# Causal score tiles of attention: matmul issue order, mask matmuls, row-maximum reductions and their semaphore counts

A Trainium2 kernel in raw Bass, reviewed for correctness before it was run.

## The reference

~~~python
import numpy as np
import jax
import jax.numpy as jnp
def _softmax(x, axis=-1):
    return jax.nn.softmax(x, axis=axis)
def _gelu(x):
    return jax.nn.gelu(x, approximate=True)
def _silu(x):
    return jax.nn.silu(x)
def _sigmoid(x):
    return jax.nn.sigmoid(x)
def _layernorm(x, axis=-1, eps=1e-05):
    m = jnp.mean(x, axis=axis, keepdims=True)
    v = jnp.var(x, axis=axis, keepdims=True)
    return (x - m) / jnp.sqrt(v + eps)
def _scatter_add(tgt, idx, src, axis=0):
    return tgt.at[idx].add(src)
def _segment_sum(src, seg, n):
    return jax.ops.segment_sum(src, seg, n)
kernel_name = 'mk_prb_d1_jaxref_r4_178328'
def setup_inputs(seed: int=0):
    np.random.seed(seed)
    _w = jnp.asarray
    def _L0_attn_setup():
        import jax, jax.numpy as jnp
        import numpy as np
        B, T, C = (64, 64, 256)
        N_HEAD, HEAD_SIZE, KV_RANK = (16, 64, 128)
        BLOCK_SIZE = 64
        key = jax.random.key(seed)
        ks = jax.random.split(key, 5)
        HD = N_HEAD * HEAD_SIZE
        def init(k, shape):
            fan_in = shape[0]
            bound = 1.0 / np.sqrt(fan_in)
            return jax.random.uniform(k, shape, jnp.float32, -bound, bound)
        return {'x': jax.random.normal(ks[0], (B, T, C), jnp.float32), 'w_kv_down': init(ks[1], (C, KV_RANK)), 'w_kv_up': init(ks[2], (KV_RANK, 2 * HD)), 'w_q': init(ks[3], (C, HD)), 'w_out': init(ks[4], (HD, C))}
    _L0_attn_in = _L0_attn_setup()
    def _L0_ffn_setup():
        import jax, jax.numpy as jnp
        import numpy as np
        H = 256
        I = 128
        E = 8
        K = 2
        SI = I * 2
        B, S = (2, 256)
        def _mlp(x, gw, uw, dw):
            return jax.nn.silu(x @ gw.T) * (x @ uw.T) @ dw.T
        key = jax.random.key(seed)
        ks = jax.random.split(key, 9)
        s = 0.02
        return {'x': jax.random.normal(ks[0], (B, S, H), jnp.float32), 'gate_w': jax.random.normal(ks[1], (E, H), jnp.float32) * s, 'lb_bias': jnp.zeros((E,), jnp.float32), 'expert_gate_w': jax.random.normal(ks[2], (E, I, H), jnp.float32) * s, 'expert_up_w': jax.random.normal(ks[3], (E, I, H), jnp.float32) * s, 'expert_down_w': jax.random.normal(ks[4], (E, H, I), jnp.float32) * s, 'shared_gate_w': jax.random.normal(ks[5], (SI, H), jnp.float32) * s, 'shared_up_w': jax.random.normal(ks[6], (SI, H), jnp.float32) * s, 'shared_down_w': jax.random.normal(ks[7], (H, SI), jnp.float32) * s}
    _L0_ffn_in = _L0_ffn_setup()
    _d = {'L0_attn_x': _L0_attn_in['x'], 'L0_attn_w_kv_down': _L0_attn_in['w_kv_down'], 'L0_attn_w_kv_up': _L0_attn_in['w_kv_up'], 'L0_attn_w_q': _L0_attn_in['w_q'], 'L0_attn_w_out': _L0_attn_in['w_out'], 'L0_ffn_gate_w': _L0_ffn_in['gate_w'], 'L0_ffn_lb_bias': _L0_ffn_in['lb_bias'], 'L0_ffn_expert_gate_w': _L0_ffn_in['expert_gate_w'], 'L0_ffn_expert_up_w': _L0_ffn_in['expert_up_w'], 'L0_ffn_expert_down_w': _L0_ffn_in['expert_down_w'], 'L0_ffn_shared_gate_w': _L0_ffn_in['shared_gate_w'], 'L0_ffn_shared_up_w': _L0_ffn_in['shared_up_w'], 'L0_ffn_shared_down_w': _L0_ffn_in['shared_down_w']}
    _x0 = _d['L0_attn_x']
    _d['L0_attn_x'] = jax.random.normal(jax.random.fold_in(jax.random.key(seed), 1), (8, 512, 256), dtype=_x0.dtype)
    del _x0
    return _d
def reference(L0_attn_x, L0_attn_w_kv_down, L0_attn_w_kv_up, L0_attn_w_q, L0_attn_w_out, L0_ffn_gate_w, L0_ffn_lb_bias, L0_ffn_expert_gate_w, L0_ffn_expert_up_w, L0_ffn_expert_down_w, L0_ffn_shared_gate_w, L0_ffn_shared_up_w, L0_ffn_shared_down_w):
    def _L0_attn_ref(x, w_kv_down, w_kv_up, w_q, w_out):
        import jax, jax.numpy as jnp
        import numpy as np
        B, T, C = (64, 64, 256)
        N_HEAD, HEAD_SIZE, KV_RANK = (16, 64, 128)
        BLOCK_SIZE = 64
        Bx, Tx, Cx = x.shape
        HD = N_HEAD * HEAD_SIZE
        latent_kv = x @ w_kv_down
        kv = latent_kv @ w_kv_up
        k, v = (kv[..., :HD], kv[..., HD:])
        k = k.reshape(Bx, Tx, N_HEAD, HEAD_SIZE)
        v = v.reshape(Bx, Tx, N_HEAD, HEAD_SIZE)
        q = (x @ w_q).reshape(Bx, Tx, N_HEAD, HEAD_SIZE)
        scale = HEAD_SIZE ** (-0.5)
        att = jnp.einsum('bqhd,bkhd->bhqk', q, k) * scale
        causal = jnp.tril(jnp.ones((Tx, Tx), dtype=bool))
        att = jnp.where(causal, att, -jnp.inf)
        att = jax.nn.softmax(att, axis=-1)
        y = jnp.einsum('bhqk,bkhd->bqhd', att, v)
        y = y.reshape(Bx, Tx, HD)
        return y @ w_out
    def _L0_ffn_ref(x, gate_w, lb_bias, expert_gate_w, expert_up_w, expert_down_w, shared_gate_w, shared_up_w, shared_down_w):
        import jax, jax.numpy as jnp
        import numpy as np
        H = 256
        I = 128
        E = 8
        K = 2
        SI = I * 2
        B, S = (2, 256)
        def _mlp(x, gw, uw, dw):
            return jax.nn.silu(x @ gw.T) * (x @ uw.T) @ dw.T
        b, s, h = x.shape
        xf = x.reshape(-1, h)
        logits = xf @ gate_w.T + lb_bias
        scores = jax.nn.sigmoid(logits.astype(jnp.float32))
        topw, topi = jax.lax.top_k(scores, K)
        topw = (topw / (topw.sum(-1, keepdims=True) + 1e-08)).astype(x.dtype)
        out = jnp.zeros_like(xf)
        for e in range(E):
            m = topi == e
            sel = m.any(axis=-1)
            cnt = m.sum()
            wmean = (topw * m).sum() / jnp.maximum(cnt, 1).astype(topw.dtype)
            y = _mlp(xf, expert_gate_w[e], expert_up_w[e], expert_down_w[e])
            out = out + jnp.where(sel[:, None], y * wmean, jnp.zeros((), x.dtype))
        out = out.reshape(b, s, h)
        out = out + _mlp(x, shared_gate_w, shared_up_w, shared_down_w)
        return out
    x = L0_attn_x
    xn = _layernorm(x, axis=-1)
    x = x + _L0_attn_ref(xn, L0_attn_w_kv_down, L0_attn_w_kv_up, L0_attn_w_q, L0_attn_w_out) + _L0_ffn_ref(xn, L0_ffn_gate_w, L0_ffn_lb_bias, L0_ffn_expert_gate_w, L0_ffn_expert_up_w, L0_ffn_expert_down_w, L0_ffn_shared_gate_w, L0_ffn_shared_up_w, L0_ffn_shared_down_w)
    return x
_drawn_inputs = setup_inputs
def setup_inputs(seed=0):
    import zlib
    import numpy as np
    out = dict(_drawn_inputs(seed))
    spreads = {'L0_ffn_lb_bias': (0.0, 0.8)}
    factors = {'L0_attn_w_q': 32.606,
     'L0_ffn_gate_w': 7.838,
     'L0_ffn_expert_gate_w': 6.781,
     'L0_ffn_expert_up_w': 6.696,
     'L0_ffn_expert_down_w': 6.707,
     'L0_ffn_shared_gate_w': 3.38,
     'L0_ffn_shared_up_w': 3.345,
     'L0_ffn_shared_down_w': 3.349,
     'L0_attn_w_kv_down': 4.183,
     'L0_attn_w_kv_up': 3.732,
     'L0_attn_w_out': 3.748}
    for name, (base, spread) in spreads.items():
        noise = np.random.default_rng([zlib.crc32(name.encode()), seed]).standard_normal(out[name].shape)
        drawn = base * np.exp(spread * noise) if base else spread * noise
        out[name] = jnp.asarray(drawn.astype(out[name].dtype))
    for name, factor in factors.items():
        out[name] = (out[name] * factor).astype(out[name].dtype)
    return out
~~~

## The kernel before

This version passed the check below.

Parts that the change does not touch are left out, as marked.

~~~python
from contextlib import ExitStack
import concourse.bass as bass
from concourse import mybir
F32 = mybir.dt.float32
F32R = mybir.dt.float32r
BF16 = mybir.dt.bfloat16
U32 = mybir.dt.uint32
ALU = mybir.AluOpType
ACT = mybir.ActivationFunctionType
AX = mybir.AxisListType
NBATCH = 8
T = 512
C = 256
NH = 16
NE = 8
NW = NE + 2
EPS = 1e-5
MB = 512
NBLK = 23
TOKENS = NBATCH * T
NHT = NBATCH * NH
PT_AT = [0, 512, 1152, 1024]
PT_Z = 896
PT_W = 1408
P_AT = [0, 128, 384, 768]
SPLIT_ORDER = [NE, NE + 1] + list(range(NE))
ROUTE_SUMS = 23
ROUTE_GAP = 12
ROUTE_OPS = 60
LAG = {"exp": 2, "pt": 3, "ya": 2, "y": 5, "yh": 7, "yl": 8, "q": 2, "k": 1, "v": 3, "sg": 2, "h": 0, "hh": 4, "hl":
       8, "bt": 2, "rr": 3, "rb": 9, "max": 0, "pth": 0, "yb": 1}
AT = {"query": (0.3, 1.3), "key": (2.3, 2.6), "value": (1.7, 3.0), "out_part": (4.0, 1.3), "stats": -3.7, "scale":
      -2.9, "rows": -1.3, "first": 53.0, "last": 177.0, "split": 0.9, "shared0": 19.0}
HELD = {"scores": 3, "transposes": 4, "attend": 4, "query": 3, "key": 4, "value": 3, "gate_up": 4, "out_part": 1,
        "down": 2, "recip_rows": 1, "block_rows": 4}
TAKERS = ("norm_rows", "gate_logits", "gate_columns", "latent", "query", "key", "value", "out_part", "gate_up", "down",
# ... lines 37 to 45 left out
def work_order():
# ... lines 47 to 84 left out
    for i in range(3):
        at(17.5, "ring_load", i)
    first_block, last_block = AT["first"], AT["last"]
    plan = [((32 * b + 9) if b else AT["shared0"], [("s", b, 0), ("s", b, 1)]) for b in range(NBATCH)]
    plan += [(first_block + j * (last_block - first_block) / (NBLK - 1), [("r", j)]) for j in range(NBLK)]
    plan.sort(key=lambda x: x[0])
    now = 0
    for start, group in plan:
        k0 = len(items)
        groups.append((k0, len(group)))
        for item in group:
            now = max(now + 2.5, start)
            k = len(items)
            items.append(item + (len(groups) - 1,))
# ... lines 99 to 111 left out
    for b in range(NBATCH):
        own = b >= 5
        if not own:
            at(32 * b + 38, "store", b)
        f = max(fix_at, 32 * b + 34) if own else fix_at
        f = min(f, 2 * NHT + 4)
        fix_at = f + 8
        at(f, "rows_load", b)
        if not own:
            at(f, "aside_load", b)
        at(max(f + 4, 32 * b + 38 if own else 0), "combine", b)
    put("norm_stats", 0)
    put("split_w", "d")
# ... lines 125 to 130 left out
    def place(u, end):
# ... lines 132 to 139 left out
        if u < 0:
            tick(3)
    for P in range(min(fill) // 4, max(fill) // 4 + 1):
        end = P > NHT // 2
        if 0 <= P < NHT // 2:
            put("recip", P)
        if 0 <= P + 1 < NHT // 2:
            for j in range(2):
                put("scores", P + 1, j)
                tick()
        place(4 * P, end)
        for h in range(2):
            n = 2 * P - 1 + h
            if h:
                if 0 <= P + 1 < NHT // 2:
                    put("scores", P + 1, 2)
                    tick()
                place(4 * P + 2, end)
# ... lines 158 to 160 left out
            if 0 <= P < NHT // 2:
                for j in range(3):
                    put("transposes", n + 1, j)
                    tick()
                if not h:
                    put("recip_rows", P)
                    tick()
# ... lines 168 to 182 left out
def attention_moe_kernel(nc, x, w_q, w_kvd, w_kvu, w_out, gate_w, lb_bias, w_moe, consts, out):
    ctx = ExitStack()
    with ctx:
        def sb(name, shape, dt=F32):
            return ctx.enter_context(nc.sbuf_tensor(name, shape, dt))
        def new_sem(name):
            return ctx.enter_context(nc.semaphore("s_" + name))
        wqH = sb("wqH", [128, 2, 1024], F32R)
        wqL = sb("wqL", [128, 2, 1024], F32R)
        wkH = sb("wkH", [128, 1024], F32R)
        wkL = sb("wkL", [128, 1024], F32R)
        wvH = sb("wvH", [128, 1024], F32R)
        wvL = sb("wvL", [128, 1024], F32R)
        wdH = sb("wdH", [128, 2, 128], F32R)
        wdL = sb("wdL", [128, 2, 128], F32R)
        woH = sb("woH", [128, 8, 256], F32R)
        woL = sb("woL", [128, 8, 256], F32R)
        wr = sb("wr", [128, 3, 2, 768], F32R)
        xs = sb("xs", [128, 2, 2, 512], F32R)
        xg = sb("xg", [128, 2, 2, 512], F32R)
        lat = sb("lat", [128, 2, 512], F32R)
        vv = sb("vv", [128, 2, 4, 4, 128], F32R)
        qk = sb("qk", [128, 2, 2, 2, 512], F32R)
        pp = sb("pp", [128, 4, 1280])
        ptH = sb("ptH", [128, PT_W], F32R)
        ptL = sb("ptL", [128, PT_W], F32R)
        rb = sb("rb", [128, 512])
        yf = sb("yf", [128, 512])
        yy = sb("yy", [128, 2, 2, 512], F32R)
        acc = sb("acc", [128, 3, 4, 256])
        xr = sb("xr", [128, 4, 256])
        hf = sb("hf", [128, 2, 512])
        hh = sb("hh", [128, 3, 2, 512], F32R)
        ident = sb("ident", [128, 128])
        identb = sb("identb", [128, 2, 128], BF16)
        maskb = sb("maskb", [128, 2, 256], BF16)
        gw = sb("gw", [128, 2, 8])
        gwH = sb("gwH", [128, 2, 8], F32R)
        gwL = sb("gwL", [128, 2, 8], F32R)
        lb = sb("lb", [128, 8])
        ones = sb("ones", [128, 128])
        st = sb("st", [128, 4, 6])
        mv = sb("mv", [128, 4, 2])
        ve = sb("ve", [128, 4])
        half = sb("half", [128, 4])
        rstd = sb("rstd", [128, 4])
        nmax = sb("nmax", [128, 4, 4])
        rs = sb("rs", [128, 4, 8])
        rr = sb("rr", [128, 4, 8])
        rrT = sb("rrT", [8, 2, 128])
        lg = sb("lg", [128, 32, 8])
        kc = sb("kc", [128, 136])
        m1 = sb("m1", [128, 32])
        m2 = sb("m2", [128, 32])
        m3 = sb("m3", [128, 32])
        e1 = sb("e1", [128, 8])
        wm = sb("wm", [128, 8])
        PS = [ctx.enter_context(nc.psum_tensor(f"PS{i}", [128, 512], F32)) for i in range(8)]
        xs_d = nc.dram_tensor("xs_scratch", [NBATCH, 128, 2048], F32)
        wm_d = nc.dram_tensor("wm_scratch", [NW * 128, 1536], F32)
        xn_d = nc.dram_tensor("xn_scratch", [TOKENS, C], F32)
        id_d = nc.dram_tensor("id_scratch", [NBLK * MB, 1], F32)
        y_d = nc.dram_tensor("y_scratch", [NBLK * MB, C], F32)
        rr_d = nc.dram_tensor("rr_scratch", [4, 2, 4, 128], F32)
        part_d = nc.dram_tensor("part_scratch", [TOKENS, C], F32)
# ... lines 248 to 265 left out
        p_xt, p_lgt, p_lgc, p_tot, p_idt, p_lat, p_q, p_k, p_v = (
            new_sem("p_" + n) for n in ("xt", "lgt", "lgc", "tot", "idt", "lat", "q", "k", "v"))
        p_S, p_T, p_rb, p_PV, p_out, p_bt, p_gu, p_dn = (
            new_sem("p_" + n) for n in ("S", "T", "rb", "PV", "out", "bt", "gu", "dn"))
        a_whi, a_xth, a_lgr, a_sig, a_lat, a_q, a_k, a_v, a_exp, a_pt, a_rb, a_yb, a_yh, a_wo = (
            new_sem("a_" + n) for n in ("whi", "xth", "lgr", "sig", "lat", "q", "k", "v", "exp", "pt", "rb", "yb", "yh",
                                        "wo"))
        a_wm, a_bt, a_tanh, a_hh, a_ys = (new_sem("a_" + n) for n in ("wm", "bt", "tanh", "hh", "ys"))
        v_cst, v_wlo, v_st, v_mv, v_xn, v_xtl, v_lg, v_ro, v_tot, v_tokens, v_lat, v_q, v_k, v_v = (
            new_sem("v_" + n) for n in ("cst", "wlo", "st", "mv", "xn", "xtl", "lg", "ro", "tot", "tokens", "lat", "q",
                                        "k", "v"))
        v_max, v_pt, v_rr, v_ya, v_bt, v_sg, v_h, v_add, v_fx = (
            new_sem("v_" + n) for n in ("max", "pt", "rr", "ya", "bt", "sg", "h", "add", "fx"))
        g_cst, g_ve, g_rstd, g_xn, g_wm, g_wo, g_y, g_yl, g_hl = (
            new_sem("g_" + n) for n in ("cst", "ve", "rstd", "xn", "wm", "wo", "y", "yl", "hl"))
# ... lines 281 to 303 left out
        def last_add(b):
            return max(fixed[b, 0], fixed[b, 1])
        def split_done(i):
            q = SPLIT_ORDER.index(i)
# ... lines 308 to 310 left out
        released_by = {
            "scores": lambda P, jh: (a_exp, 8 * P + (2, 4, 5, 6, 7, 8)[jh]),
            "transposes": lambda n, j: (v_pt, 3 * n + j + 1),
            "norm_rows": lambda b, c: (v_xtl, 2 * b + c + 1),
# ... lines 315 to 332 left out
        for at_tick, t in enumerate(ticks):
            for piece in t:
                if piece[0] == "totals":
                    takers = [("totals", 0, 0), ("totals", 1, 0)]
                elif piece[0] == "scores":
                    takers = [("scores", piece[1], 2 * piece[2]), ("scores", piece[1], 2 * piece[2] + 1)]
                elif piece[0] in released_by:
                    takers = [(tuple(piece) + (0, 0))[:3]]
# ... lines 341 to 347 left out
        def bank(*piece):
            return bank_of[piece]
        def released(*piece):
            before = before_of[piece]
            if not before:
                return g_cst, 1
            return released_by[before[0]](*before[1:])
# ... lines 355 to 372 left out
        ROUTE = ["s", "w", "c0", "c1", "A", "tot", "pos", "tri"]
# ... lines 374 to 392 left out
        def out_w(c):
            s = slice(c * 1024, c * 1024 + 1024)
            return (w_out[:, s],) + tuple(a[:, :, :].rearrange("p c n -> p (c n)")[:, s] for a in (woH, woL))
        def rows128(d):
            return d.rearrange("(t p) c -> p t c", p=128)
        def tile2(g):
            return g[:, :].rearrange("p (t n) -> p t n", t=2)
        def S_tiles(j):
            return (0, 1) if j == 0 else (j + 1,)
        def exps(n, t):
            P, h = divmod(n, 2)
            return 8 * P + (1 + 2 * h, 2 + 2 * h, 5 + h, 7 + h)[t]
        def f32(a):
            return a.bitcast(F32)
        def sync_program(e):
            w = Waits(e)
            e.dma_start(x_in(0), rows128(x[0])).then_inc(d_xin[0], 16)
            e.dma_start(ident[:, :], consts[:, 0:128]).then_inc(d_ident, 16)
            e.dma_start(hf[:, 0, 0:384], consts[:, 0:384]).then_inc(d_mask, 16)
            e.dma_start(hf[0:64, 1, 0:384], consts[64:128, 0:384]).then_inc(d_mask, 16)
            e.dma_start(hf[64:128, 1, 0:384], consts[0:64, 0:384]).then_inc(d_mask, 16)
            e.dma_start(gw[:, :, :], gate_w).then_inc(d_gw, 16)
            e.dma_start(lb[:, :], lb_bias).then_inc(d_lb, 16)
# ... lines 416 to 518 left out
                        e.dma_start(rows128(out[i]), acc[:, 2, :, :]).then_inc(d_fstore, 16)
                    else:
                        e.dma_start(rows128(out[i]), acc[:, i % 2, :, :]).then_inc(d_store[i % 2], 16)
                elif kind == "w_out" and lag == 0:
                    if i:
                        w.wait_ge(g_wo, 1)
                    else:
                        w.wait_ge(v_wlo, whi_at["k"])
                    e.dma_start(acc[:, 0, :, :].rearrange("p t n -> p (t n)"), out_w(i)[0]).then_inc(d_wout, 16)
            w.wait_ge(d_fstore, 16 * 5)
            w.wait_ge(d_store[0], 16 * 4)
            w.wait_ge(d_store[1], 16 * 4)
        def tensor_program(e):
            w = Waits(e)
            def three(o, pairs, first=True, last=True):
                for i, (aH, aL, bH, bL) in enumerate(pairs):
                    e.matmul(o, aH, bH, start=first and i == 0, stop=False)
                    e.matmul(o, aH, bL, start=False, stop=False)
                    done = e.matmul(o, aL, bH, start=False, stop=last and i == len(pairs) - 1)
                return done
            for lag, kind, i, j in walk():
                if lag:
                    continue
                if kind in released_by and kind not in ("totals", "scores"):
                    g = bank(kind, i, j)
                    free = released(kind, i, j)
                if kind == "scores":
                    w.wait_ge(v_q, i + 1)
                    w.wait_ge(v_k, i + 1)
                    w.wait_ge(v_cst, 4)
                    banks = [bank(kind, i, 2 * j + h) for h in range(2)]
                    for h in range(2):
                        w.wait_ge(*released(kind, i, 2 * j + h))
                    kH, qH = qk[:, i % 2, 0, 0, :], qk[:, i % 2, 0, 1, :]
                    kL, qL = qk[:, i % 2, 1, 0, :], qk[:, i % 2, 1, 1, :]
                    for t in S_tiles(j):
                        n = max(256, 128 * (t + 1))
                        at = 256 if t == 1 else 0
                        q = slice(128 * t, 128 * t + 128)
                        for a, m, first in ((qH, kH, True), (qH, kL, False), (qL, kH, False)):
                            for h in range(2):
                                r = slice(64 * h, 64 * h + 64)
                                e.matmul(banks[h][:, at:at + n], a[r, q], m[r, 0:n], start=first, stop=False)
                        m0, mn = (at, 256) if t == 0 else (at + 128 * t, 128)
                        for u in range(2):
                            for h in range(2):
                                r = slice(64 * h, 64 * h + 64)
                                done = e.matmul(banks[h][:, m0:m0 + mn], identb[r, u, :], maskb[r, u, 0:mn], start=False,
                                                stop=u == 1)
                                if u == 1 and t == S_tiles(j)[-1]:
                                    done.then_inc(p_S, 1)
                elif kind == "transposes":
                    w.wait_ge(*free)
                    for kt, q0, at in ([(j, j, 0)] if j < 2 else [(3, 3, 0), (2, 2, 128)]):
                        for t in range(q0, 4):
                            w.wait_ge(a_exp, exps(i, t))
                            o = g[:, at + 128 * (t - q0):at + 128 * (t - q0) + 128]
                            done = e.transpose(o, pp[:, i % 4, P_AT[t] + 128 * kt:P_AT[t] + 128 * kt + 128], ident[:, :])
                    done.then_inc(p_T, 1)
                elif kind == "attend":
                    Gr = i // 4
                    w.wait_ge(v_v, 2 * Gr + 2)
                    w.wait_ge(v_pt, 3 * i + 1)
                    w.wait_ge(*free)
                    for kt in range(4):
                        w.wait_ge(v_pt, 3 * i + min(kt, 2) + 1)
                        q0, at, n = ((0, 0, 512), (128, 512, 384), (256, 1152, 256), (256, 896, 256))[kt]
                        for m in (ptH, ptL):
                            done = e.matmul(g[:, q0:q0 + n], vv[:, Gr % 2, kt, i % 4, :], m[:, at:at + n],
                                            start=kt == 0 and m is ptH, stop=kt == 3 and m is ptL)
                    done.then_inc(p_PV, 1)
                elif kind == "recip_rows":
                    w.wait_ge(v_rr, i + 1)
                    w.wait_ge(*free)
                    e.transpose(g[0:8, 0:128], rr[:, i % 4, :], ident[:, :]).then_inc(p_rb, 1)
                elif kind == "query":
                    b, p = divmod(i, 8)
                    s = slice(p * 128, p * 128 + 128)
                    w.wait_ge(*xs_ready(b))
                    w.wait_ge(v_wlo, whi_at["q1"])
# ... lines 599 to 601 left out
                elif kind == "key":
                    b, p = divmod(i, 8)
                    s = slice(p * 128, p * 128 + 128)
                    w.wait_ge(v_lat, b + 1)
                    w.wait_ge(v_wlo, whi_at["k"])
                    w.wait_ge(*free)
                    three(g[:, :], [(wkH[:, s], wkL[:, s], lat[:, 0, :], lat[:, 1, :])]).then_inc(p_k, 1)
                elif kind == "value":
                    b, g4 = divmod(i, 4)
                    s = slice(g4 * 256, g4 * 256 + 256)
                    w.wait_ge(v_lat, b + 1)
                    w.wait_ge(v_wlo, whi_at["v"])
                    w.wait_ge(*free)
                    for n in range(2):
                        t = slice((2 * j + n) * 128, (2 * j + n) * 128 + 128)
                        done = three(g[:, n * 256:n * 256 + 256], [(lat[:, 0, t], lat[:, 1, t], wvH[:, s], wvL[:, s])])
                    done.then_inc(p_v, 1)
                elif kind == "latent":
                    w.wait_ge(*xs_ready(i))
# ... lines 621 to 624 left out
                elif kind == "out_part":
# ... lines 626 to 629 left out
                    for n in range(2):
                        t = slice((2 * j + n) * 128, (2 * j + n) * 128 + 128)
                        done = three(g[:, 256 * n:256 * n + 256],
                                     [(yy[:, p, 0, t], yy[:, p, 1, t], woH[:, 2 * g4 + p, :], woL[:, 2 * g4 + p, :])
                                      for p in range(2)])
                    done.then_inc(p_out, 1)
                elif kind == "norm_rows":
                    w.wait_ge(*scaled(i))
                    w.wait_ge(d_ident, 16)
                    w.wait_ge(*free)
                    for t in range(4):
                        done = e.transpose(g[:, t * 128:t * 128 + 128], x_in(i)[:, t, j * 128:j * 128 + 128], ident[:, :])
                    done.then_inc(p_xt, 1)
                elif kind == "gate_logits":
                    w.wait_ge(v_xtl, 2 * i + 2)
                    w.wait_ge(v_cst, 2)
                    w.wait_ge(*free)
                    three(g[0:8, :], [(gwH[:, c, :], gwL[:, c, :]) + xT_part(i, c) for c in range(2)]).then_inc(p_lgt, 1)
                elif kind == "gate_columns":
                    w.wait_ge(a_lgr, i + 1)
                    w.wait_ge(*free)
                    for t in range(4):
                        done = e.transpose(g[:, 8 * t:8 * t + 8], hf[0:8, 1, 128 * t:128 * t + 128], ident[0:8, 0:8])
                    done.then_inc(p_lgc, 1)
                elif kind == "totals":
                    g, g2 = bank("totals", 0, 0), bank("totals", 1, 0)
                    w.wait_ge(v_ro, ROUTE_SUMS)
                    w.wait_ge(g_cst, 1)
                    w.wait_ge(d_tri, 16)
                    w.wait_ge(*released("totals", 0, 0))
                    w.wait_ge(*released("totals", 1, 0))
                    e.matmul(g[:, 0:256], ones[:, :], rv("A"), start=True, stop=True)
                    e.matmul(g[:, 256:512], rv("tri", 128), rv("A"), start=True, stop=True).then_inc(p_tot, 1)
                    e.matmul(g2[:, 0:8], ones[:, :], e1[:, :], start=True, stop=True).then_inc(p_tot, 1)
                elif kind == "tokens_columns":
                    w.wait_ge(d_idl, 16)
# ... lines 666 to 668 left out
                elif kind == "block_rows":
                    w.wait_ge(d_xr, 64 * i + 64)
                    w.wait_ge(*free)
                    for t in range(4):
                        done = e.transpose(g[:, t * 128:t * 128 + 128], xr[:, t, j * 128:j * 128 + 128], ident[:, :])
                    done.then_inc(p_bt, 1)
                elif kind == "gate_up":
                    item = items[i]
# ... lines 677 to 688 left out
                elif kind == "down":
# ... lines 690 to 692 left out
                    for n in range(2):
                        t = slice((2 * j + n) * 128, (2 * j + n) * 128 + 128)
                        done = three(g[:, 256 * n:256 * n + 256],
                                     [(hh[:, k % 3, 0, t], hh[:, k % 3, 1, t], wr[:, k % 3, 0, 512:768],
                                       wr[:, k % 3, 1, 512:768]) for k in range(k0, k0 + n_items)])
                    done.then_inc(p_dn, 1)
        def scalar_program(e):
            w = Waits(e)
            def copy(o, i):
                return e.activation(o, i, ACT.Copy)
            for lag, kind, i, j in walk():
# ... lines 704 to 722 left out
                elif kind == "gate_logits" and lag == 0:
                    w.wait_ge(p_lgt, i + 1)
                    if i:
                        w.wait_ge(p_lgc, i)
                    copy(hf[0:8, 1, :], bank(kind, i, j)[0:8, :]).then_inc(a_lgr, 1)
                elif kind == "routing" and lag == 0:
                    w.wait_ge(v_lg, NBATCH)
# ... lines 730 to 732 left out
                    e.activation(rv("s"), lgf, ACT.Exp, scale=-1.0).then_inc(a_sig, 1)
                elif kind == "latent" and lag == 0:
                    w.wait_ge(p_lat, i + 1)
                    if i:
                        w.wait_ge(p_k, 8 * i)
                        w.wait_ge(p_v, 8 * i)
                    copy(lat[:, 0, :], bank(kind, i, j)[:, :]).then_inc(a_lat, 1)
                elif kind == "query" and lag == 0:
                    w.wait_ge(p_q, i + 1)
                    if i >= 2:
                        w.wait_ge(p_S, 6 * (i - 1))
                    copy(qk[:, i % 2, 0, 1, :], bank(kind, i, j)[:, :]).then_inc(a_q, 1)
                elif kind == "key" and lag == 0:
                    w.wait_ge(p_k, i + 1)
                    if i >= 2:
                        w.wait_ge(p_S, 6 * (i - 1))
                    e.activation(qk[:, i % 2, 0, 0, :], bank(kind, i, j)[:, :], ACT.Copy, scale=0.125).then_inc(a_k, 1)
                elif kind == "value" and lag == 0:
                    w.wait_ge(p_v, 2 * i + j + 1)
                    if i >= 2:
                        w.wait_ge(p_PV, 4 * (i - 2) + 4)
                    copy(vv[:, i % 2, 2 * j:2 * j + 2, :, 0:64],
                         bank(kind, i, j)[:, :].rearrange("p (t h n) -> p t h n", t=2, h=4)).then_inc(a_v, 1)
                elif kind == "scores" and lag == LAG["exp"]:
                    for h in range(2):
                        g = bank(kind, i, 2 * j + h)
                        w.wait_ge(v_max, 6 * i + 2 * j + h + 1)
                        for t in S_tiles(j):
                            n = 128 * (t + 1)
                            at = 256 if t == 1 else 0
                            b = 2 * (i % 2) + h
                            if i >= 2:
                                w.wait_ge(p_T, 3 * (2 * (i - 2) + h) + min(t, 2) + 1)
                            else:
                                w.wait_ge(v_wlo, whi_at["q1"])
                            if i >= 4:
                                w.wait_ge(v_rr, i - 3)
                            e.activation(pp[:, b, P_AT[t]:P_AT[t] + n], g[:, at:at + n], ACT.Exp,
                                         bias=nmax[:, b, t:t + 1],
                                         accum_out=rs[:, i % 4, 2 * t + h:2 * t + h + 1]).then_inc(a_exp, 1)
                elif kind == "transposes" and lag == LAG["pth"]:
                    at, n = ((0, 512), (512, 384), (1024, 384))[j]
                    w.wait_ge(p_T, 3 * i + j + 1)
                    if i:
                        w.wait_ge(p_PV, i)
                    else:
                        w.wait_ge(g_cst, 4)
                    copy(ptH[:, at:at + n], bank(kind, i, j)[:, 0:n]).then_inc(a_pt, 1)
                elif kind == "recip_rows" and lag == 0:
                    w.wait_ge(p_rb, i + 1)
                    if i >= 2:
                        w.wait_ge(d_rr, 16 * i - 16)
                    copy(rrT[:, i % 2, :], bank(kind, i, j)[0:8, 0:128]).then_inc(a_rb, 1)
                elif kind == "attend" and lag == LAG["yb"]:
                    P, h = divmod(i, 2)
                    w.wait_ge(p_PV, i + 1)
                    if P:
                        w.wait_ge(g_yl, P)
                    copy(yf[64 * h:64 * h + 64, :], bank(kind, i, j)[64:128, :]).then_inc(a_yb, 1)
                elif kind == "attend" and lag == LAG["yh"] and i % 2:
                    P = i // 2
# ... lines 794 to 802 left out
                elif kind == "gate_up" and lag == 0 and j == 0:
# ... lines 804 to 806 left out
                    else:
                        w.wait_ge(p_lgc, NBATCH)
                    e.activation(hf[:, i % 2, :], bank(kind, i, j)[:, :], ACT.Tanh, scale=0.5).then_inc(a_tanh, 1)
                elif kind == "gate_up" and lag == LAG["hh"] and j == 1:
                    w.wait_ge(v_h, i + 1)
                    if i >= 3:
                        w.wait_ge(p_dn, down_done(i - 3))
                    else:
                        w.wait_ge(d_wmd[0], 16 * (NW // 2))
                        w.wait_ge(d_wmd[1], 16 * (NW // 2))
                    copy(hh[:, i % 3, 0, :], hf[:, i % 2, :]).then_inc(a_hh, 1)
                elif kind == "down" and lag == 0 and items[groups[i][0]][0] == "r":
                    b = items[groups[i][0]][1]
# ... lines 820 to 825 left out
        def route_ops(e, w):
# ... lines 827 to 840 left out
            def reduce(o, a, op):
                own()
                e.tensor_reduce(o, a, AX.X, op).then_inc(v_ro, 1)
            def recip(o):
                own()
# ... lines 846 to 861 left out
            yield
            reduce(m1[:, :], rv3("s"), ALU.max)
            yield
            for k, m in enumerate((m1, m2)):
                if k:
                    own()
                    e.scalar_tensor_tensor(rv("s"), rv("c0"), -4.0, rv("s"), ALU.mult, ALU.add).then_inc(v_ro, 1)
                    yield
                    reduce(m2[:, :], rv3("s"), ALU.max)
                    yield
                tt(rv3(f"c{k}"), rv3("s"), bm(m), ALU.is_equal)
                yield
                tt(rv3(f"c{k}"), rv3(f"c{k}"), bt(rank), ALU.mult)
                yield
                reduce(m3[:, :], rv3(f"c{k}"), ALU.max)
                yield
                tt(rv3(f"c{k}"), rv3(f"c{k}"), bm(m3), ALU.is_equal)
# ... lines 879 to 912 left out
            n_tok = rv(a_)[:, 248:256]
            ts(e1[:, :], n_tok, 1.0, None, ALU.max)
            yield
            recip(e1[:, :])
# ... lines 917 to 945 left out
                yield
            tb = rv("tot", 8 * NBLK).rearrange("p (a b) -> p a b", b=8)
            be = rv("A", NBLK)
            tt(tb, upto.unsqueeze(1).to_broadcast([128, NBLK, 8]), jc.unsqueeze(2).to_broadcast([128, NBLK, 8]), ALU.is_le)
            yield
            reduce(be, tb, ALU.add)
            yield
            ts(be, be, float(NE - 1), 128.0, ALU.min, ALU.mult)
            yield
            own()
            e.tensor_scalar(be, be, pcol, None, ALU.add).then_inc(v_ro, 1)
            yield
            cp(row_of, be)
            assert count[0] == ROUTE_OPS, count[0]
            yield
        def vector_program(e):
            w = Waits(e)
            route = route_ops(e, w)
            def low(o, a, hi):
                return e.tensor_tensor(o, a, f32(hi), ALU.subtract)
            w.wait_ge(d_gw, 16)
            e.tensor_copy(gwH[:, :, :], gw[:, :, :]).then_inc(v_cst, 1)
            w.wait_ge(v_cst, 1)
            low(gwL[:, :, :], gw[:, :, :], gwH[:, :, :]).then_inc(v_cst, 1)
            w.wait_ge(d_mask, 48)
            e.tensor_copy(identb[:, :, :], hf[:, :, 0:128]).then_inc(v_cst, 1)
            e.tensor_copy(maskb[:, :, :], hf[:, :, 128:384]).then_inc(v_cst, 1)
            for lag, kind, i, j in walk():
                if kind == "norm_stats" and lag == 0:
                    a = x_in(i)
                    w.wait_ge(d_xin[i % 2], 16 * (i // 2 + 1))
                    if i:
                        w.wait_ge(v_mv, 4 * i)
                    for t in range(4):
                        e.bn_stats(st[:, t, :], a[:, t, :]).then_inc(v_st, 1)
                    if i:
                        w.wait_ge(*scaled(i - 1))
                        w.wait_ge(g_ve, i)
                    for t in range(4):
                        w.wait_ge(v_st, 4 * i + t + 1)
                        e.bn_aggr(mv[:, t, :], st[:, t, :]).then_inc(v_mv, 1)
                elif kind == "norm_scale" and lag == 0 and i == 0:
                    a = x_in(i)
                    w.wait_ge(g_rstd, i + 1)
                    for t in range(4):
                        e.tensor_scalar(a[:, t, :], a[:, t, :], mv[:, t, 0:1], rstd[:, t:t + 1], ALU.subtract,
                                        ALU.mult).then_inc(v_xn, 1)
                elif kind == "split_w" and lag == 0:
                    raw, _, oH, oL = raw_w[i]
                    w.wait_ge(a_whi, whi_at[i])
                    low(oL, raw, oH).then_inc(v_wlo, 1)
                elif kind == "norm_rows" and lag == 1:
                    oH, oL = xT_part(i, j)
# ... lines 999 to 1017 left out
                elif kind == "tokens_columns" and lag == 0:
                    w.wait_ge(p_idt, 1)
                    w.wait_ge(v_ro, ROUTE_OPS)
                    e.tensor_copy(token_of, bank(kind, i, j)[:, 0:4 * NBLK]).then_inc(v_tokens, 1)
                elif kind == "latent" and lag == 1:
                    w.wait_ge(a_lat, i + 1)
                    low(lat[:, 1, :], bank(kind, i, j)[:, :], lat[:, 0, :]).then_inc(v_lat, 1)
                elif kind == "query" and lag == LAG["q"]:
                    w.wait_ge(a_q, i + 1)
                    low(qk[:, i % 2, 1, 1, :], bank(kind, i, j)[:, :], qk[:, i % 2, 0, 1, :]).then_inc(v_q, 1)
                elif kind == "key" and lag == LAG["k"]:
                    w.wait_ge(a_k, i + 1)
                    e.scalar_tensor_tensor(qk[:, i % 2, 1, 0, :], bank(kind, i, j)[:, :], 0.125, f32(qk[:, i % 2, 0, 0, :]),
                                           ALU.mult, ALU.subtract).then_inc(v_k, 1)
                elif kind == "value" and lag == LAG["v"]:
                    w.wait_ge(a_v, 2 * i + j + 1)
                    low(vv[:, i % 2, 2 * j:2 * j + 2, :, 64:128],
                        bank(kind, i, j)[:, :].rearrange("p (t h n) -> p t h n", t=2, h=4),
                        vv[:, i % 2, 2 * j:2 * j + 2, :, 0:64]).then_inc(v_v, 1)
                elif kind == "scores" and lag == LAG["max"]:
                    for h in range(2):
                        g = bank(kind, i, 2 * j + h)
                        b = 2 * (i % 2) + h
                        if i >= 2:
                            w.wait_ge(a_exp, exps(2 * (i - 2) + h, S_tiles(j)[-1]))
                        w.wait_ge(p_S, 6 * i + 2 * j + h + 1)
                        if j == 0:
                            e.tensor_reduce(nmax[:, b, 0:2], g[:, :].rearrange("p (t k) -> p t k", t=2), AX.X, ALU.max,
                                            negate=True).then_inc(v_max, 1)
                        else:
                            e.tensor_reduce(nmax[:, b, j + 1:j + 2], g[:, 0:128 * (j + 2)], AX.X, ALU.max,
                                            negate=True).then_inc(v_max, 1)
                elif kind == "transposes" and lag == LAG["pt"]:
                    at, n = ((0, 512), (512, 384), (1024, 384))[j]
                    w.wait_ge(a_pt, 3 * i + j + 1)
                    low(ptL[:, at:at + n], bank(kind, i, j)[:, 0:n], ptH[:, at:at + n]).then_inc(v_pt, 1)
                elif kind == "recip" and lag == 0:
                    w.wait_ge(a_exp, 8 * i + 8)
                    if i >= 4:
                        w.wait_ge(p_rb, i - 3)
                    e.reciprocal(rr[:, i % 4, :], rs[:, i % 4, :]).then_inc(v_rr, 1)
                elif kind == "attend" and lag == LAG["ya"]:
                    s = slice(64 * (i % 2), 64 * (i % 2) + 64)
                    w.wait_ge(a_yb, i + 1)
                    e.tensor_tensor(yf[s, :], bank(kind, i, j)[0:64, :], yf[s, :], ALU.add).then_inc(v_ya, 1)
                elif kind == "out_part" and lag == 0:
                    b = i // 4
                    a = acc[:, b % 2, 2 * j:2 * j + 2, :]
                    w.wait_ge(p_out, 2 * i + j + 1)
                    w.wait_ge(d_acc[b % 2], 16 * (b // 2 + 1))
                    w.wait_ge(v_add, added[kind, i, j] - 1)
                    e.tensor_tensor(a, a, tile2(bank(kind, i, j)), ALU.add).then_inc(v_add, 1)
                elif kind == "down" and lag == 0 and items[groups[i][0]][0] == "s":
                    b = items[groups[i][0]][1]
                    a = acc[:, b % 2, 2 * j:2 * j + 2, :]
                    w.wait_ge(p_dn, 2 * i + j + 1)
                    w.wait_ge(d_acc[b % 2], 16 * (b // 2 + 1))
# ... lines 1075 to 1079 left out
                elif kind == "gate_up" and lag == LAG["sg"] and j == 0:
                    t = hf[:, i % 2, :]
                    w.wait_ge(a_tanh, i + 1)
                    e.scalar_tensor_tensor(t, t, 1.0, bank(kind, i, j)[:, :], ALU.add, ALU.mult).then_inc(v_sg, 1)
                elif kind == "gate_up" and lag == LAG["h"] and j == 1:
                    t = hf[:, i % 2, :]
                    w.wait_ge(p_gu, 2 * i + 2)
                    w.wait_ge(v_sg, i + 1)
# ... lines 1088 to 1106 left out
        def gpsimd_program(e):
# ... lines 1108 to 1112 left out
            for lag, kind, i, j in walk():
# ... lines 1114 to 1177 left out
                elif kind == "gate_up" and lag == LAG["hl"] and j == 1:
# ... lines 1179 to 1181 left out
                    else:
                        w.wait_ge(d_wmd[0], 16 * (NW // 2))
                        w.wait_ge(d_wmd[1], 16 * (NW // 2))
                    e.tensor_tensor(hh[:, i % 3, 1, :], hf[:, i % 2, :], f32(hh[:, i % 3, 0, :]),
                                    ALU.subtract).then_inc(g_hl, 1)
                elif kind == "attend" and lag == LAG["y"] and i % 2:
                    P = i // 2
# ... lines 1189 to 1191 left out
                elif kind == "attend" and lag == LAG["yl"] and i % 2:
                    P = i // 2
# ... lines 1194 to 1212 left out
def kernel(**inputs):
# ... lines 1214 to 1236 left out
    arrays = {
# ... lines 1238 to 1243 left out
        "lb_bias": np.tile(a["L0_ffn_lb_bias"][None, :], (128, 1)),
# ... lines 1245 to 1247 left out
    arrays = {f"in_{k}": np.ascontiguousarray(v) for k, v in arrays.items()}
    nc = bacc.Bacc("TRN2", target_bir_lowering=False, num_devices=1)
    args = [nc.dram_tensor(k, v.shape, mybir.dt.from_np(v.dtype), kind="ExternalInput").ap() for k, v in arrays.items()]
    args.append(nc.dram_tensor("out_0", (NBATCH, T, C), F32, kind="ExternalOutput").ap())
# ... lines 1252 to 1255 left out
~~~

## The change

The change groups the score matmuls of query tiles 1 and 2 into one run on TensorE. The products of both tiles go back to back, and the mask matmuls of both follow. The mask shrinks to the 128-column diagonal block, and the matmul for the lower 64 query rows covers only columns 64 to 127, where its mask can be nonzero. VectorE now reduces each query tile over exactly the columns that are read, so `v_max` counts one step per tile and uses the same numbering as `a_exp`.

~~~diff
--- before.py
+++ after.py
@@ -214,9 +214,9 @@
         hf = sb("hf", [128, 2, 512])
         hh = sb("hh", [128, 3, 2, 512], F32R)
         ident = sb("ident", [128, 128])
         identb = sb("identb", [128, 2, 128], BF16)
-        maskb = sb("maskb", [128, 2, 256], BF16)
+        maskb = sb("maskb", [128, 2, 128], BF16)
         gw = sb("gw", [128, 2, 8])
         gwH = sb("gwH", [128, 2, 8], F32R)
         gwL = sb("gwL", [128, 2, 8], F32R)
         lb = sb("lb", [128, 8])
@@ -541,33 +541,38 @@
                     continue
                 if kind in released_by and kind not in ("totals", "scores"):
                     g = bank(kind, i, j)
                     free = released(kind, i, j)
-                if kind == "scores":
+                if kind == "scores" and j == 1:
+                    pass
+                elif kind == "scores":
                     w.wait_ge(v_q, i + 1)
                     w.wait_ge(v_k, i + 1)
                     w.wait_ge(v_cst, 4)
-                    banks = [bank(kind, i, 2 * j + h) for h in range(2)]
-                    for h in range(2):
-                        w.wait_ge(*released(kind, i, 2 * j + h))
                     kH, qH = qk[:, i % 2, 0, 0, :], qk[:, i % 2, 0, 1, :]
                     kL, qL = qk[:, i % 2, 1, 0, :], qk[:, i % 2, 1, 1, :]
-                    for t in S_tiles(j):
-                        n = max(256, 128 * (t + 1))
-                        at = 256 if t == 1 else 0
-                        q = slice(128 * t, 128 * t + 128)
-                        for a, m, first in ((qH, kH, True), (qH, kL, False), (qL, kH, False)):
+                    runs = (((0, 0, 256, 0),), ((1, 256, 256, 0), (2, 0, 384, 1))) if j == 0 else (((3, 0, 512, 2),),)
+                    for run in runs:
+                        for t, at, n, jj in run:
+                            q = slice(128 * t, 128 * t + 128)
                             for h in range(2):
-                                r = slice(64 * h, 64 * h + 64)
-                                e.matmul(banks[h][:, at:at + n], a[r, q], m[r, 0:n], start=first, stop=False)
-                        m0, mn = (at, 256) if t == 0 else (at + 128 * t, 128)
-                        for u in range(2):
-                            for h in range(2):
-                                r = slice(64 * h, 64 * h + 64)
-                                done = e.matmul(banks[h][:, m0:m0 + mn], identb[r, u, :], maskb[r, u, 0:mn], start=False,
-                                                stop=u == 1)
-                                if u == 1 and t == S_tiles(j)[-1]:
-                                    done.then_inc(p_S, 1)
+                                w.wait_ge(*released(kind, i, 2 * jj + h))
+                            for a, m, first in ((qH, kH, True), (qH, kL, False), (qL, kH, False)):
+                                for h in range(2):
+                                    r = slice(64 * h, 64 * h + 64)
+                                    e.matmul(bank(kind, i, 2 * jj + h)[:, at:at + n], a[r, q], m[r, 0:n], start=first,
+                                             stop=False)
+                        for t, at, n, jj in run:
+                            m0 = at + 128 * t
+                            for first in (True, False):
+                                for h in range(2):
+                                    r = slice(64 * h, 64 * h + 64)
+                                    c = 0 if first else 64
+                                    u = h if first else 1 - h
+                                    done = e.matmul(bank(kind, i, 2 * jj + h)[:, m0 + c:m0 + 128], identb[r, u, :],
+                                                    maskb[r, u, c:128], start=False, stop=not first)
+                                    if t and not first:
+                                        done.then_inc(p_S, 1)
                 elif kind == "transposes":
                     w.wait_ge(*free)
                     for kt, q0, at in ([(j, j, 0)] if j < 2 else [(3, 3, 0), (2, 2, 128)]):
                         for t in range(q0, 4):
@@ -755,13 +760,13 @@
                          bank(kind, i, j)[:, :].rearrange("p (t h n) -> p t h n", t=2, h=4)).then_inc(a_v, 1)
                 elif kind == "scores" and lag == LAG["exp"]:
                     for h in range(2):
                         g = bank(kind, i, 2 * j + h)
-                        w.wait_ge(v_max, 6 * i + 2 * j + h + 1)
                         for t in S_tiles(j):
                             n = 128 * (t + 1)
                             at = 256 if t == 1 else 0
                             b = 2 * (i % 2) + h
+                            w.wait_ge(v_max, exps(2 * i + h, max(t, 1)))
                             if i >= 2:
                                 w.wait_ge(p_T, 3 * (2 * (i - 2) + h) + min(t, 2) + 1)
                             else:
                                 w.wait_ge(v_wlo, whi_at["q1"])
@@ -968,9 +973,9 @@
             w.wait_ge(v_cst, 1)
             low(gwL[:, :, :], gw[:, :, :], gwH[:, :, :]).then_inc(v_cst, 1)
             w.wait_ge(d_mask, 48)
             e.tensor_copy(identb[:, :, :], hf[:, :, 0:128]).then_inc(v_cst, 1)
-            e.tensor_copy(maskb[:, :, :], hf[:, :, 128:384]).then_inc(v_cst, 1)
+            e.tensor_copy(maskb[:, :, :], hf[:, :, 128:256]).then_inc(v_cst, 1)
             for lag, kind, i, j in walk():
                 if kind == "norm_stats" and lag == 0:
                     a = x_in(i)
                     w.wait_ge(d_xin[i % 2], 16 * (i // 2 + 1))
@@ -1040,13 +1045,11 @@
                         b = 2 * (i % 2) + h
                         if i >= 2:
                             w.wait_ge(a_exp, exps(2 * (i - 2) + h, S_tiles(j)[-1]))
                         w.wait_ge(p_S, 6 * i + 2 * j + h + 1)
-                        if j == 0:
-                            e.tensor_reduce(nmax[:, b, 0:2], g[:, :].rearrange("p (t k) -> p t k", t=2), AX.X, ALU.max,
-                                            negate=True).then_inc(v_max, 1)
-                        else:
-                            e.tensor_reduce(nmax[:, b, j + 1:j + 2], g[:, 0:128 * (j + 2)], AX.X, ALU.max,
+                        for t in S_tiles(j):
+                            at = 256 if t == 1 else 0
+                            e.tensor_reduce(nmax[:, b, t:t + 1], g[:, at:at + 128 * (t + 1)], AX.X, ALU.max,
                                             negate=True).then_inc(v_max, 1)
                 elif kind == "transposes" and lag == LAG["pt"]:
                     at, n = ((0, 512), (512, 384), (1024, 384))[j]
                     w.wait_ge(a_pt, 3 * i + j + 1)
~~~

## The check

The check is the build for the chip, then a run in the instruction-level simulator with its race detector on. The run must end, and the outputs must be finite and agree with the reference within bounds. The ways it can end:

A. it passes
B. a data race: two accesses to the same memory (SBUF, PSUM or DRAM) that nothing orders, a PSUM bank conflict among them
C. a semaphore race: a wait that different increments can meet, or an increment or clear that is not ordered with a wait and can change what the wait sees
D. deadlock or hang: instructions wait on each other for ever, whether the build finds the cycle, the simulator stops, or the run times out
E. NaN or inf turns up in an output or on the way
F. wrong values: finite, but they differ from the reference by more than the check allows
G. a read of memory that was never written or still holds another tile's data, or an access out of bounds
H. the build refuses the kernel: no space, an operand or instruction that the hardware rules do not allow, or a check of the builder such as low-precision accumulation
I. the chip stops the program with an error

## The review, before the run

**Issue order and deadlock (least trusted).** PE now issues tile 2 inside piece j=0 and does nothing at j=1. In the second run it waits for `released(kind, i, 2 * jj + h)` of the j=1 banks before the tile-1 masks, which carry `p_S` 6i+1 and 6i+2. VectorE's j=0 maximum (lag 0) needs those counts. A cycle would arise if the release of a j=1 bank stood behind that maximum on VectorE.

- `put("scores", P + 1, j)` followed by `tick()` runs for j=0 and j=1 with nothing between. No bank taker sits between the two pieces, so the previous owner of a j=1 bank was issued on PE before j=0.
- Call the j=0 tick τ. In steady state, where no fill follows them, the transposes of the previous head sit at τ-3, τ-2 and τ-1. By `HELD` = 4 they hold three banks until τ+1, τ+2 and τ+3.
- The attend appears to sit at τ-4 in that case, with fills no later. The other five banks are then due by τ, and j=0 and j=1 take four of them.
- Owners at τ-4 or before release at lag 3 at the latest, so by VectorE tick τ-1, ahead of the maximum.
- The allocator body and `walk()` are not shown. A first-fit allocator that handed over the first transposes' bank would release it at tick τ, lag 3. That is safe only if older work is walked first. Startup value pieces (`HELD` 3, lag 3) carry the same small doubt.

**`p_S` counts.** `if t and not first` increments for t=1, 2 and 3 on both heads, which is 6 per pair in the order t1h0, t1h1, t2h0, t2h1, t3h0, t3h1. The reader waits for `6 * i + 2 * j + h + 1`, which matches. Tile 0 has no increment, but it precedes tile 1 on PE. The `qk` reuse wait `6 * (i - 1)` still means every score matmul of pair i-2 is done.

**`v_max` counts.** There are now 8 per pair: h0t0, h0t1, h1t0, h1t1, h0t2, h1t2, h0t3, h1t3. `exps` gives 1+2h, 2+2h, 5+h and 7+h, the same order. Using `max(t, 1)` makes the tile-0 exp wait for both reductions of its bank. ScalarE therefore never reads that bank while VectorE does, a pairing the Trainium skill's PSUM page counts as a collision. Waits on ScalarE are monotone: 2, 2, 4, 4, 5, 6, 7, 8.

**Accumulation bits.** The Trainium skill's PSUM page says a starting matmul clears the written bits of the whole bank in its quadrants. Tiles 0 and 1 share a bank, and tile 0 is a run of its own whose masks finish before tile 1 starts. Tiles 1 and 2 interleave, but in different banks. Columns left without `stop=True` existed before (tile 1, columns 256 to 383) and were read.

**Row groups.** Head 0 always uses rows 0 to 63 and head 1 rows 64 to 127, into separate banks, as before.

**Mask halves.** Index 1 of `identb` and `maskb` holds the swapped halves.
- First pass, `u = h`: both heads select mask rows 0 to 63 over columns 0 to 127.
- Second pass, `u = 1 - h`: both select rows 64 to 127 over columns 64 to 127. Those rows mask only k > q ≥ 64, so the skipped columns hold zeros.
- Offsets `m0 = at + 128 * t` give 0, 384, 256 and 384, each the diagonal block. Operand and output widths agree at 128 and 64.

**Unmasked columns.** Tile 0 still computes 256 columns, and 128 to 255 are now unmasked. The reduction reads `at:at + 128 * (t + 1)`, which is 0:128, and the exp reads the same 128, so they never reach a result.

**Constants.** `maskb` is [128, 2, 128], copied from `hf[:, :, 128:256]` after `d_mask` 48. `v_cst` still reaches 4. SBUF use falls.

**`nmax` reuse.** The wait on `exps(2 * (i - 2) + h, S_tiles(j)[-1])` covers tile 0 as well, because ScalarE runs tile 0 before tile 1.

**Numerics.** Products, mask values and maxima over valid columns are unchanged.

Chances: A 86%, B 3%, C 1%, D 6%, E 0.5%, F 2%, G 0.5%, H 0.5%, I 0.5%.

Forecast: A

## The result

The version passed the check.

## An earlier try

An earlier version of this change failed with a data race:

~~~text
PsumBankConflict: PSUM bank conflict (core 0): Activation READ(PS6) and the earlier DVE READ(PS6) both use PSUM bank 6, partitions 0-31, and nothing orders them: the earlier instruction is DVE instruction #29 and engine Activation is only synchronized with DVE instructions through #28. Two engines may not access one 2048-byte PSUM bank within the same 32-partition quadrant at the same time, reads included and whether or not their bytes overlap (here partitions 0-127 on DVE and 0-127 on Activation): the bank is one single-ported RAM per partition and the hardware does not arbitrate. On trn2 the NEFF runs to completion and NRT reports TRAINIUM_NC_ERROR_TYPE_PSUM_COLLISION (NRT_EXEC_COMPLETED_WITH_ERR, code 1004), a colliding read can return corrupted data and a colliding Activation or DVE write is mostly dropped; measured for every pairing of a PE write, an Activation read or write and a DVE read or write in one block, clean across quadrants and across banks. Order the two with a semaphore wait, or put them on different banks. (neuron-cc's scheduler fences such pairs, in a pass concourse does not run; Tile serializes the accesses to each PSUM bank.)
[cut]
~~~

From that version to this one:

~~~diff
--- before.py
+++ after.py
@@ -759,19 +759,19 @@
                     copy(vv[:, i % 2, 2 * j:2 * j + 2, :, 0:64],
                          bank(kind, i, j)[:, :].rearrange("p (t h n) -> p t h n", t=2, h=4)).then_inc(a_v, 1)
                 elif kind == "scores" and lag == LAG["exp"]:
                     for h in range(2):
                         g = bank(kind, i, 2 * j + h)
                         for t in S_tiles(j):
                             n = 128 * (t + 1)
                             at = 256 if t == 1 else 0
                             b = 2 * (i % 2) + h
-                            w.wait_ge(v_max, exps(2 * i + h, t))
+                            w.wait_ge(v_max, exps(2 * i + h, max(t, 1)))
                             if i >= 2:
                                 w.wait_ge(p_T, 3 * (2 * (i - 2) + h) + min(t, 2) + 1)
                             else:
                                 w.wait_ge(v_wlo, whi_at["q1"])
                             if i >= 4:
                                 w.wait_ge(v_rr, i - 3)
                             e.activation(pp[:, b, P_AT[t]:P_AT[t] + n], g[:, at:at + n], ACT.Exp,
                                          bias=nmax[:, b, t:t + 1],
                                          accum_out=rs[:, i % 4, 2 * t + h:2 * t + h + 1]).then_inc(a_exp, 1)
~~~

## Which parts matter

Each of these was run through the same check:

- the change without its part at lines 549 to 569 (from `banks = [bank(kind, i, 2 * j + h) for h in range(2)]`) of the kernel before: was refused by the build ("IndexError: slice (Some(0), Some(256), None) for dimension 2 is out of range [0, 128] for [128, 2, 128] /   line 1252, in kernel: attention_moe_kernel(nc, *args) /   line 1210, in attention_moe_kernel: @block.tensor")
- the change without its part at lines 759 to 759 (from `w.wait_ge(v_max, 6 * i + 2 * j + h + 1)`) of the kernel before: passed the check
- the change without its part at lines 972 to 1048 (from `e.tensor_copy(maskb[:, :, :], hf[:, :, 128:384]).then_inc(v_cst, 1)`) of the kernel before: was refused by the build ("AssertionError: tensor_copy free size mismatch: AP[0] has 256 elements per partition, AP[1] has 512 elements per partition /   line 1257, in kernel: attention_moe_kernel(nc, *args) /   line 1209, in attention_moe_kernel: @block.vector")

## Why

**The exp against the row maxima (decided by a run).** Score tiles 0 and 1 of one head share a PSUM bank, and VectorE now reads that bank twice, once per tile. The line that keeps ScalarE off it is `w.wait_ge(v_max, exps(2 * i + h, max(t, 1)))`.

For h=0 the `v_max` steps are 8i+1 (tile 0) and 8i+2 (tile 1); for h=1 they are 8i+3 and 8i+4. Since `exps` gives 1+2h and 2+2h, the tile-0 exp waits for 8i+2 or 8i+4, after both reductions.

The earlier try had `exps(2 * i + h, t)`. Its tile-0 exp waited only for its own maximum, while the tile-1 reduction, the next VectorE instruction, read the same bank. That fits the message: "engine Activation is only synchronized with DVE instructions through #28", the conflicting read being #29. The diff printed between the two versions is this one argument. Both accesses are reads of different columns; the conflict is by bank and quadrant.

**The run without the part at line 759 does not test this.** By its line range, that run restores only the old wait and keeps the new one. The old wait asks for 6i+2j+h+1, which is lower in every case. At i=0 it is 1, 2, 3, 4, 5, 6, where the new waits reach 2, 4, 5, 6, 7, 8. It is redundant, so the pass says nothing about removing the new wait.

**The other two left-out runs** were refused by the build because the mask is half as wide: a slice of 256 columns out of 128, and a copy of 256 against 512 elements. They show that when the mask's width is halved, its copy and use must change with it. They show nothing about issue order or reductions.

**Written bits.** A matmul with `start=True` clears the written bits of its whole bank in the quadrants it writes, as the Trainium skill's page "PSUM — Partial Sum Buffer" states. The grouping `((0, 0, 256, 0),), ((1, 256, 256, 0), (2, 0, 384, 1))` finishes tile 0's masks before tile 1 starts in that bank. Tiles 1 and 2, which do interleave, have `jj` 0 and 1 and so different banks. Had tiles 0 and 1 formed one run, tile 0's masks would on a chip have met cleared bits and overwritten its scores (not run).

**Mask halves.** `u = h if first else 1 - h` picks query rows 0 to 63 for both heads in the first pass and rows 64 to 127 in the second. Only the second may drop columns 0 to 63. Keeping index 0 first for both heads would trim the wrong rows for head 1 (not run).

**`p_S` counts.** `if t and not first` gives six increments per pair, in the order that `6 * i + 2 * j + h + 1` expects. Counting tile 0 as well would give eight and let readers pass early (not run).

**Columns read.** Tile 0 leaves columns 128 to 255 unmasked. The new reduction reads `g[:, at:at + 128 * (t + 1)]`, so they never enter a maximum. The old reduction over all 256 columns would have included them (not run).

**Early issue of tile 2.** TensorE now waits for the j=1 banks inside piece j=0, before the tile-1 masks that raise `p_S`. The waits go through `released(kind, i, 2 * jj + h)`, and the run ended, so no cycle exists in this schedule. The allocator and `walk()` are left out above, so the code shown does not prove it for another schedule.

## On a chip

The "PSUM — Partial Sum Buffer" page says matmuls from different row tiles that write one bank and quadrant at the same time also collide; by the code the two heads use rows 0 to 63 and 64 to 127 but separate banks, so that rule is kept. Nothing shown gives a run on a chip, or says whether the new issue order is faster there.

## The review in hindsight

The review was right. The deciding step was "Using `max(t, 1)` makes the tile-0 exp wait for both reductions of its bank", with the remark that ScalarE then never reads the bank while VectorE does. The earlier try failed on that pair of reads, and the final version differs from it in that argument.

The count of eight `v_max` steps per pair in the same order as `exps`, and the separate run for tile 0, were also worked out from the lines.

The deadlock argument was weaker. It rested on `HELD` values and on "The attend appears to sit at τ-4", and the review said openly that the allocator was not shown. The 6% it kept for a deadlock was closed by the run, not by the argument. The allocator and `walk()`, on which it turned, are left out of the text printed.

## What to carry to other kernels

When one reduction over a PSUM bank is split into several, recheck every other engine that reads or writes the bank in the same quadrants: its wait must cover the last of the split reads, not only the one that makes its operand, unless the reads it does not cover wait for its access. Two reads of disjoint columns by different engines, with nothing to order them, still conflict on one bank and quadrant. When matmuls are regrouped, keep a second `start=True` out of a bank and quadrant until every accumulation already open there, masks included, has been issued. When a run with a part left out passes or is refused, check first which lines it really restored.
